# A change to a kernel

A Trainium2 kernel in Tile for eight cores. Each change is traced through the code before it is run; then its result is given, and at the end why.

## The inputs

From the reference program:

~~~python
kernel_name = 'mk_decoder_preln_d1_seqx_r4_683c66'
~~~

The reference program's inputs, by name, type and shape, before any split over the cores:

~~~text
x: bfloat16 [32, 128, 256]
ctx_1024: bfloat16 [32, 128, 256]
L0_attn_Wq: bfloat16 [256, 256]
L0_attn_bq: bfloat16 [256]
L0_attn_Wk: bfloat16 [256, 256]
L0_attn_bk: bfloat16 [256]
L0_attn_Wv: bfloat16 [256, 256]
L0_attn_bv: bfloat16 [256]
L0_attn_Wo: bfloat16 [256, 256]
L0_attn_bo: bfloat16 [256]
L0_xattn_Wq: bfloat16 [256, 256]
L0_xattn_Wk: bfloat16 [256, 256]
L0_xattn_Wv: bfloat16 [256, 256]
L0_ffn_w1_w: bfloat16 [1024, 256]
L0_ffn_w1_s: bfloat16 [1024]
L0_ffn_w2_w: bfloat16 [1024, 256]
L0_ffn_w2_s: bfloat16 [1024]
L0_ffn_h1_w: bfloat16 [1024, 1024]
L0_ffn_h1_s: bfloat16 [1024]
L0_ffn_h2_w: bfloat16 [1024, 1024]
L0_ffn_h2_s: bfloat16 [1024]
L0_ffn_w3_w: bfloat16 [256, 1024]
L0_ffn_w3_s: bfloat16 [256]
~~~

## The kernel

This version passes the check below. Parts that the changes do not touch are left out, as marked.

~~~python
from contextlib import ExitStack
from concourse import mybir
F32 = mybir.dt.float32
BF16 = mybir.dt.bfloat16
ACT = mybir.ActivationFunctionType
ALU = mybir.AluOpType
AX = mybir.AxisListType
ENG = mybir.EngineType
GROUPS = [list(range(8))]
EIGHT = ("core_a", "core_b", "hbm")
NB = 4
CARRY = 2
LOW, HIGH = 1e-20, 1e20
def input_shard_spec():
    rows = (EIGHT, None)
    vec = (EIGHT,)
    return {
        "x": (EIGHT, None, None),
        "ctx_1024": (EIGHT, None, None),
        "L0_ffn_w1_w": rows,
        "L0_ffn_w2_w": rows,
        "L0_ffn_h1_w": rows,
        "L0_ffn_h2_w": rows,
        "L0_ffn_w3_w": rows,
        "L0_ffn_w1_s": vec,
        "L0_ffn_w2_s": vec,
        "L0_ffn_h1_s": vec,
        "L0_ffn_h2_s": vec,
        "L0_ffn_w3_s": vec,
    }
ON_DVE = {
    ("aT", 2), ("aT", 3), ("cT", 1), ("cT", 2), ("fw", 0), ("fw", 2), ("kT", 1), ("kT", 2), ("q2", 1), ("q2", 2),
    ("v2", 1), ("xT1", 1), ("xT1", 2), "xWv",
}
MASKS = ["ddps", "dppp", "dppp", "dppp"]
X2_POOL = {0, 1}
GATE_POOL = {(0, 0), (0, 2), (1, 0), (1, 2)}
V_BIAS = ["e", "e", "e", "p"]
ODD_ACT = {0, 3}
SPLIT = {0}
SEQUENCE = [
    2, 4, 3, 0, 47, 48, 49, 5, 50, 1, 7, 6, 9, 51, 8, 119, 52, 53, 120, 121, 10, 188, 54, 122, 189, 58, 190, 55, 62,
    123, 191, 59, 56, 124, 63, 60, 112, 57, 40, 61, 13, 41, 192, 64, 125, 14, 65, 193, 113, 69, 130, 219, 66, 126,
    68, 70, 67, 42, 131, 71, 150, 44, 72, 19, 73, 74, 43, 75, 194, 81, 20, 127, 17, 76, 77, 195, 25, 18, 128, 11,
    196, 129, 15, 78, 12, 132, 16, 133, 21, 197, 136, 117, 45, 138, 22, 137, 26, 140, 46, 134, 79, 139, 199, 118,
    80, 198, 23, 135, 141, 30, 200, 82, 27, 24, 201, 83, 202, 142, 143, 84, 144, 250, 207, 114, 28, 145, 85, 181,
    146, 205, 86, 147, 87, 116, 115, 148, 251, 208, 182, 149, 88, 186, 203, 209, 206, 29, 151, 89, 187, 252, 152,
    204, 90, 183, 253, 153, 91, 254, 184, 255, 92, 154, 210, 211, 256, 155, 212, 257, 213, 93, 185, 156, 214, 258,
    31, 215, 95, 259, 157, 260, 94, 216, 158, 32, 159, 217, 98, 99, 96, 218, 160, 33, 261, 97, 220, 161, 289, 262,
    100, 221, 263, 101, 162, 102, 268, 103, 163, 34, 264, 222, 104, 269, 35, 164, 167, 223, 270, 36, 224, 265, 105,
    168, 225, 106, 166, 107, 266, 108, 165, 226, 267, 169, 109, 170, 227, 37, 171, 110, 228, 271, 172, 38, 111, 272,
    229, 173, 273, 279, 321, 275, 230, 274, 335, 174, 322, 324, 326, 276, 323, 336, 175, 277, 331, 39, 325, 337,
    327, 176, 280, 281, 338, 282, 332, 231, 278, 328, 329, 339, 333, 235, 330, 334, 283, 234, 344, 284, 177, 285,
    233, 340, 232, 178, 341, 286, 236, 237, 342, 287, 238, 343, 239, 345, 288, 240, 241, 346, 242, 347, 243, 290,
    348, 349, 244, 291, 245, 350, 292, 246, 351, 293, 294, 247, 295, 352, 248, 179, 296, 354, 249, 353, 297, 355,
    298, 180, 356, 299, 378, 300, 357, 379, 369, 380, 358, 374, 381, 370, 372, 411, 371, 375, 359, 373, 376, 412,
    364, 377, 413, 360, 365, 414, 367, 415, 361, 366, 407, 362, 416, 368, 301, 363, 417, 408, 419, 303, 418, 409,
    382, 410, 387, 423, 302, 424, 420, 304, 428, 421, 305, 429, 422, 425, 306, 307, 308, 388, 383, 384, 385, 309,
    389, 386, 310, 320, 390, 311, 426, 312, 430, 313, 391, 431, 314, 427, 315, 392, 316, 432, 438, 317, 393, 394,
    395, 318, 433, 396, 434, 319, 459, 463, 460, 451, 461, 464, 455, 462, 452, 435, 453, 456, 439, 457, 454, 440,
    465, 441, 466, 458, 472, 442, 473, 474, 397, 398, 399, 400, 467, 401, 468, 469, 470, 402, 471, 403, 436, 404,
    477, 405, 437, 478, 406, 443, 444, 475, 445, 482, 446, 476, 483, 447, 479, 480, 484, 481, 448, 485, 449, 492,
    486, 450, 487, 488, 493, 489, 494, 490, 495, 491, 496,
]
class Bank:
    def __init__(self, kind, dtype=F32):
        self.kind, self.dtype = kind, dtype
        self.rels, self.slot, self.t = 0, None, None
    def __getitem__(self, k):
        return self.t[k]
class Op:
    def __init__(self, eng, cost, fn, deps, acq, rel, table, rows):
        self.eng, self.cost, self.fn, self.deps = eng, cost, fn, deps
        self.acq, self.rel, self.table, self.rows = acq, rel, table, rows
        self.end, self.weight = None, 0.8 if rows else 1.0
class Clock:
    TICK, START = 8192 / 2.4, 8650
    def __init__(self):
        self.columns = [0.0] * 64
    def pace(self, t):
        k = min(int((t + self.START) / self.TICK), 63)
        if self.columns[k - 1] < 3060:
            return 1.625
        return 1.0 if self.columns[k - 2] >= 3060 else 0.8125
    def count(self, t0, t1, columns):
        for k in range(64):
            lo, hi = max(t0, k * self.TICK - self.START), min(t1, (k + 1) * self.TICK - self.START)
            if hi > lo:
                self.columns[k] += columns * (hi - lo) / (t1 - t0)
class Plan:
    KINDS = {"mm": (0, 1, 2, 3), "f": (2, 3, 0, 1), "s": (4, 5, 6, 7)}
    def __init__(self, idle):
        self.ops = []
        self.idle = idle
    def op(self, eng, cost, fn, deps=(), acq=(), rel=(), table=None, rows=False):
        o = Op(eng, cost, fn, [d for d in deps if d is not None], list(acq), list(rel), table, rows)
        for b in o.rel:
            b.rels += 1
        self.ops.append(o)
        return o
    def replay(self):
        free = list(range(8))
        for o in self.ops:
            for b in o.acq:
                b.slot = free.pop(0)
            o.fn()
            for b in o.rel:
                b.rels -= 1
                if b.rels == 0:
                    free.append(b.slot)
    def at(self, t):
        o = Op("X", 0, None, [], [], [], None, False)
        o.end = t
        return o
    def order(self, sequence):
        free = {e: 0.0 for e in ("PE", "ACT", "DVE", "POOL", "WIRE")}
        slot_free = [0.0] * 8
        table, rows = "exp", False
        s_left = sum(1 for o in self.ops if any(b.kind == "s" for b in o.acq))
        out, clock = [], Clock()
        for i in sequence:
            o = self.ops[i]
            t, pick = max(free[o.eng], self.after(o)), []
            for b in o.acq:
                allowed = self.KINDS[b.kind] + (self.KINDS["s"] if b.kind == "f" and s_left == 0 else ())
                pick.append(min((i for i in allowed if i not in pick), key=lambda i: slot_free[i]))
                t = max(t, slot_free[pick[-1]] + 190)
            assert t < float("inf"), "no bank"
            cost = o.cost
            if o.eng == "PE":
                begun = max(free["PE"], 700)
                pace = clock.pace(begun)
                n = int((t - begun - 50) / 107 if pace > 1.5 else (t - begun - 100) * 0.85 / 66)
                unused = [i for i in range(8) if slot_free[i] <= begun]
                if n > 0 and unused:
                    out.append(lambda n=n, i=unused[0]: self.idle(i, n))
                    clock.count(begun, begun + n * 66 * pace, n * 128)
                cost = o.cost * clock.pace(t)
                clock.count(t, t + cost, o.cost * 1.94 * o.weight)
                if o.rows != rows:
                    cost += 108
                rows = o.rows
            if o.table and o.table != table:
                cost += 1283
                table = o.table
            o.end = t + cost
            free[o.eng] = o.end
            for b, i in zip(o.acq, pick):
                b.slot, b.done = i, 0.0
                slot_free[i] = float("inf")
# ... lines 151 to 159 left out
    def after(o):
        t = 0.0
        for d in o.deps:
            if d.eng != o.eng:
                t = max(t, d.end + (0 if d.eng == "X" else 350 if d.eng == "WIRE" or o.eng == "WIRE" else 190))
            elif o.eng not in ("PE", "WIRE"):
                t = max(t, d.end + 125)
        return t
def kernel(tc, ins, outs):
# ... lines 169 to 172 left out
    def idle(slot, n):
        t = pp.tile([128, 512], F32, name="idle", tag=f"p{slot}", bufs=1)
        for _ in range(n):
            pe.matmul(t[:, 0:128], lhsT=zeros["w"][:], rhs=zeros["w"][:], start=True, stop=True)
    plan = Plan(idle)
    into = [plan]
    def op(*a, **k):
        return into[-1].op(*a, **k)
    with ExitStack() as stack:
# ... lines 182 to 184 left out
        def single(shape, dtype, name):
            return cp.tile(shape, dtype, name=name)
        def psum(b):
            n = 512 if b.dtype == F32 else 1024
            b.t = pp.tile([128, n], b.dtype, name=f"ps{b.slot}", tag=f"p{b.slot}", bufs=1)
        class Buf:
            def __init__(self, shape, dtype, name, bufs):
                self.args = (shape, dtype, name, bufs)
                self.t = None
            def __getitem__(self, k):
                if self.t is None:
                    shape, dtype, name, bufs = self.args
                    self.t = wp.tile(shape, dtype, name=name, bufs=bufs)
                return self.t[k]
# ... lines 199 to 217 left out
        def load_w(eng, n, t):
            wnat[n] = single([128, 2, 256], BF16, n)
            eng.dma_start(out=wnat[n][:], in_=ins["L0_" + n].rearrange("(m p) i -> p m i", p=128))
            came[n] = plan.at(t)
        def load_ffn(eng, n, p, when):
            t = single([p, ins["L0_ffn_" + n + "_w"].shape[1]], BF16, n + "n")
            s = single([p, 1], BF16, n + "s")
            eng.dma_start(out=t[:], in_=ins["L0_ffn_" + n + "_w"][:, :])
            eng.dma_start(out=s[:], in_=ins["L0_ffn_" + n + "_s"][:].unsqueeze(1))
            nat[n] = (t, s)
            came[n] = plan.at(when)
# ... lines 229 to 259 left out
        v1 = [single([128, 16, 17], BF16, f"v1_{b}") for b in range(NB)]
        v2 = [single([128, 16, 17], BF16, f"v2_{b}") for b in range(NB)]
        recs = single([128, NB, 16], F32, "recs")
        def mk_band():
            pool.memset(band[:], 0.0)
            pool.affine_select(out=band[:], in_=band[:], compare_op=ALU.not_equal, fill=1.0,
                               base=0, pattern=[[-32, 4], [-16, 2], [-1, 16]], channel_multiplier=1)
        def mk_par():
            dve.tensor_reduce(out=par[:], in_=band[:].rearrange("p j a d -> p a j d"), axis=AX.XY, op=ALU.add)
            dve.tensor_scalar(out=parq[:], in0=par[:], scalar1=0.25, scalar2=None, op0=ALU.mult)
        def mk_causal():
            pool.memset(causal[:], 1.0)
            pool.affine_select(out=causal[:], in_=causal[:], compare_op=ALU.is_ge, fill=0.0,
                               base=0, pattern=[[0, 4], [1, 128]], channel_multiplier=-1)
        def mk_ones():
            for t in v1 + v2:
                pool.memset(t[:, :, 16:17], 1.0)
            pool.memset(y[CARRY][:, 256:], 0.0)
# ... lines 278 to 282 left out
        def evac(key, n, dst, src, deps, rel, half=False):
            if key in ON_DVE:
                cost = (n / 1.92 if half else n / 0.96) + 66
                return op("DVE", cost, lambda: dve.tensor_copy(out=dst(), in_=src()), deps, rel=rel)
            return op("ACT", n / 1.2 + 51, lambda: act.copy(out=dst(), in_=src()), deps, rel=rel)
        def flat(t):
            return t.rearrange("p a b -> p (a b)")
        def prep(n, key):
            wT[n] = single([128, 2, 256], BF16, n + "T")
            b = Bank("mm", BF16)
            def mm():
                psum(b)
                for kb in range(2):
                    for mb in range(2):
                        c = kb * 256 + mb * 128
                        pe.transpose(b[:, c : c + 128], wnat[n][:, mb, kb * 128 : kb * 128 + 128], ident[:])
            t = op("PE", 264, mm, [came[n]], acq=[b])
            wready[n] = evac(key, 512, lambda: flat(wT[n][:]), lambda: b[:, 0:512], [t], [b], True)
# ... lines 301 to 321 left out
        def open_link():
            link["cc"] = stack.enter_context(
                tc.collective(replica_groups=GROUPS, shared_outs=[d for d, _ in shared], sems=len(shared) - 3))
        def send(i):
            cc = link["cc"]
            d, s = shared[i]
            inc = cc.remote_dma_broadcast_einops(d, s, remote_sem=cc.sems[i], repeat="R p f -> S p R f")
            cc.wait_inc(cc.sems[i], inc, acquire=[d])
        c_link = op("POOL", 200, open_link)
        def scaled(n, extra=None):
            t, s = nat[n]
            def f():
                if extra is None:
                    dve.tensor_scalar(out=t[:], in0=t[:], scalar1=s[:], scalar2=None, op0=ALU.mult)
                else:
                    dve.tensor_scalar(out=t[:], in0=t[:], scalar1=s[:], scalar2=extra, op0=ALU.mult, op1=ALU.mult)
            return t, op("DVE", 129 + t.shape[1] * 0.261, f, [came[n]])
        def ffn_weight(i):
            b = Bank("mm", BF16)
            if i == 0:
                srcs = [scaled("w1", 0.5), scaled("w2")]
                def mm():
                    psum(b)
                    for w, (o, _) in enumerate(srcs):
                        for kb in range(2):
                            c = (w * 2 + kb) * 128
                            pe.transpose(b[:, c : c + 128], o[:, kb * 128 : kb * 128 + 128], ident[:])
                cols, dst = 512, shared[0][1]
            else:
                srcs = [scaled(("h1", "h2", "w3")[i - 1])]
                p = 32 if i == 3 else 128
                cols, dst = 8 * p, shared[i][1]
                def mm():
                    psum(b)
                    for kb in range(8):
                        pe.transpose(b[:, kb * p : kb * p + p], srcs[0][0][:, kb * 128 : kb * 128 + 128], ident[0:p, 0:p])
            t = op("PE", (264, 528, 528, 200)[i], mm, [o for _, o in srcs], acq=[b])
            e = evac(("fw", i), cols, lambda: dst, lambda: b[:, 0:cols], [t], [b], True)
            g = op("POOL", 100, lambda: send(i), [e, c_link])
            landed.append(op("WIRE", cols * 5.69, lambda: None, [g]))
        x1 = single([128, NB, 256], F32, "x1")
        x2 = single([128, NB, 256], F32, "x2")
        kT = single([128, NB, 2, 2, 128], BF16, "kT")
        x3T = single([128, NB, 2, 128], BF16, "x3T")
        def heads(t):
            return t.rearrange("p (h d) -> p h d", h=16)
        def layernorm(src, deps, cost=323):
            st = Buf([128, 6], F32, "st", 4)
            mv = Buf([128, 2], F32, "mv", 4)
            ve = Buf([128, 1], F32, "ve", 4)
            rs = Buf([128, 1], F32, "rs", 4)
            xn = Buf([128, 256], BF16, "xn", 4)
            def stats():
                dve.bn_stats(out=st[:], in_=src)
            def aggr():
                dve.bn_aggr(out=mv[:], in_=st[:])
            def eps():
                dve.tensor_scalar(out=ve[:], in0=mv[:, 1:2], scalar1=1e-5, scalar2=None, op0=ALU.add)
            def rstd():
                pool.tensor_tensor(out=rs[:], in0=ve[:], in1=halfneg[:], op=ALU.pow)
            def norm():
                dve.tensor_scalar(out=xn[:], in0=src, scalar1=mv[:, 0:1], scalar2=rs[:],
                                  op0=ALU.subtract, op1=ALU.mult)
            a = op("DVE", 335, stats, deps)
            a = op("DVE", 75, aggr, [a])
            a = op("DVE", 70, eps, [a])
            r = op("POOL", 505, rstd, [a])
            return xn, op("DVE", cost, norm, [r])
        def flip(src, ready, dst, key):
            b = Bank("mm", BF16)
            def mm():
                psum(b)
                for kb in range(2):
                    pe.transpose(b[:, kb * 128 : kb * 128 + 128], src[:, kb * 128 : kb * 128 + 128], ident[:])
            t = op("PE", 130, mm, ready, acq=[b])
            return evac(key, 256, dst, lambda: b[:, 0:256], [t], [b], True)
        def tok_major(ps, xT, w, bi=None):
            for kb in range(2):
                pe.matmul(ps[:, 0:256], lhsT=xT[:, kb, :], rhs=wT[w][:, kb, :],
                          start=(kb == 0), stop=(kb == 1 and bi is None))
            if bi is not None:
                pe.matmul(ps[:, 0:256], lhsT=ones[:], rhs=bias[:, bi, :], start=False, stop=True)
        def chan_major(ps, col, xT, w, bi=None):
            for mb in range(2):
                dst = ps[:, col + mb * 128 : col + mb * 128 + 128]
                for kb in range(2):
                    pe.matmul(dst, lhsT=w(kb, mb), rhs=xT[:, kb, :],
                              start=(kb == 0), stop=(kb == 1 and bi is None))
                if bi is not None:
                    pe.matmul(dst, lhsT=bias[:, bi, mb * 128 : mb * 128 + 128], rhs=ones[:], start=False, stop=True)
        def plain(n):
            return lambda kb, mb: wT[n][:, kb, mb * 128 : mb * 128 + 128]
        def ctx_side(b):
            cT = Buf([128, 2, 128], BF16, "cT", 3)
            f = flip(ctx_bf[:, b, :], [came["ctx"]], lambda: flat(cT[:]), ("cT", b))
            bk, bv = Bank("mm"), Bank("mm")
            def mk():
                psum(bk)
                chan_major(bk, 0, cT, plain("xattn_Wk"))
            def even():
                (dve.tensor_scalar_mul if ("kT", b) in ON_DVE else act.mul)(flat(kT[:, b, 0]), bk[:, 0:256], 0.25)
            def odd():
                if ("kT1", b) in ON_DVE:
                    dve.tensor_scalar(out=flat(kT[:, b, 1]), in0=bk[:, 0:256], scalar1=parq[:, 1:2], scalar2=None, op0=ALU.mult)
                else:
                    act.mul(out=flat(kT[:, b, 1]), in_=bk[:, 0:256], mul=parq[:, 1:2])
            def mv():
                psum(bv)
                tok_major(bv, cT, "xattn_Wv")
            t = op("PE", 264, mk, [f, wready["xattn_Wk"]], acq=[bk])
            k = [op("DVE", 335, even, [t], rel=[bk]) if ("kT", b) in ON_DVE
                 else op("ACT", 264, even, [t], rel=[bk]),
                 op("DVE", 394, odd, [t, c_par], rel=[bk]) if ("kT1", b) in ON_DVE
                 else op("ACT", 357, odd, [t, c_par], rel=[bk])]
            t = op("PE", 264, mv, [f, wready["xattn_Wv"]], acq=[bv])
            v = evac(("v2", b), 256, lambda: v2[b][:, :, 0:16], lambda: heads(bv[:, 0:256]), [t, c_ones], [bv])
            return k, v
        def pv(pts, ready, extra, v):
            o = Bank("mm")
            def mm(j, first):
                def fn():
                    if first:
                        psum(o)
                    for blk in range(2):
                        for pr in range(2):
                            h, c = blk * 8 + j * 2 + pr, (blk * 2 + pr) * 128
                            pe.matmul(o[:, h * 17 : h * 17 + 17], lhsT=pts[j][:, c : c + 128],
                                      rhs=v[:, h, :], start=True, stop=True)
                return fn
            ts = []
            for i, j in enumerate(ready):
                ts.append(op("PE", 86, mm(j, i == 0), [ready[j], extra] + ts[-1:], acq=[o] if i == 0 else ()))
                ts[-1].weight = 0.42
            return o, ts[-1]
        def hv(o):
            return o[:, 0:272].rearrange("p (h e) -> p h e", e=17)
        def attn1(b):
            xn, r = layernorm(x_bf[:, b, :], [came["x"][b]], 256)
            xT = Buf([128, 2, 128], BF16, "xT", 4)
            f = flip(xn, [r], lambda: flat(xT[:]), ("xT1", b))
            sv = Bank("mm")
            e = Buf([128, 4, 128], BF16, "e", 2)
            qk = Buf([128, 4, 128], BF16, "qk", 3)
            qm = Buf([128, 2, 128], BF16, "qm", 3)
            def mv():
                psum(sv)
                tok_major(sv, xT, "attn_Wv", 2 if V_BIAS[b] == "e" else None)
            def vadd(eng, src):
                return lambda: eng.tensor_tensor(out=v1[b][:, :, 0:16], in0=heads(src()), in1=heads(bv[:]), op=ALU.add)
            ph = []
            for blks in [(0,), (1,)] if b in SPLIT else [(0, 1)]:
                n, q = len(blks), Bank("mm")
                part = slice(blks[0], 4, 1 if n == 2 else 2)
                qpart = slice(blks[0], blks[0] + n)
                def mqk(q=q, blks=blks):
                    psum(q)
                    for i, (w, bi) in enumerate((("attn_Wq", 0), ("attn_Wk", 1))):
                        for m, blk in enumerate(blks):
                            c = (i * len(blks) + m) * 128
                            for kb in range(2):
                                pe.matmul(q[:, c : c + 128], lhsT=plain(w)(kb, blk), rhs=xT[:, kb, :], start=(kb == 0), stop=False)
                            pe.matmul(q[:, c : c + 128], lhsT=bias[:, bi, blk * 128 : blk * 128 + 128], rhs=ones[:],
                                      start=False, stop=True)
                def ex(q=q, n=n, part=part):
                    act.activation(out=e[:, part, :], in_=q[:, 0 : n * 256].rearrange("p (a b) -> p a b", b=128),
                                   func=ACT.Exp, bias=minus[:])
                def phi(q=q, n=n, part=part):
                    dve.scalar_tensor_tensor(out=qk[:, part, :], in0=e[:, part, :], scalar=1.0,
                                             in1=q[:, 0 : n * 256].rearrange("p (a b) -> p a b", b=128),
                                             op0=ALU.min, op1=ALU.max)
                def odd(qpart=qpart):
                    if b in ODD_ACT:
                        act.mul(out=qm[:, qpart, :], in_=qk[:, qpart, :], mul=par[:, 1:2])
                    else:
                        dve.tensor_scalar(out=qm[:, qpart, :], in0=qk[:, qpart, :], scalar1=par[:, 1:2],
                                          scalar2=None, op0=ALU.mult)
                t = op("PE", 396 * n, mqk, [f, wready["attn_Wq"], wready["attn_Wk"], came["bias"]], acq=[q])
                x = op("ACT", n * 256 / 1.2 + 144, ex, [t], table="exp")
                u = op("DVE", n * 256 / 0.96 + 68, phi, [x], rel=[q])
                ph.append(op("ACT", n * 107 + 186, odd, [u, c_par]) if b in ODD_ACT
                          else op("DVE", n * 35 + 127, odd, [u, c_par]))
            t = op("PE", 393 if V_BIAS[b] == "e" else 264, mv, [f, wready["attn_Wv"]], acq=[sv])
            if V_BIAS[b] == "e":
                vr = evac(("v1", b), 256, lambda: v1[b][:, :, 0:16], lambda: heads(sv[:, 0:256]), [t, c_ones], [sv])
            elif V_BIAS[b] == "v":
                vr = op("DVE", 335, vadd(dve, lambda: sv[:, 0:256]), [t, c_ones, came["bo"]], rel=[sv])
            else:
                vb = Buf([128, 256], BF16, "vb", 2)
                vr = evac(("v1", b), 256, lambda: vb[:], lambda: sv[:, 0:256], [t], [sv])
                vr = op("POOL", 623, vadd(pool, lambda: vb[:]), [vr, c_ones, came["bo"]])
            sb = [Bank("s") for j in range(4)]
            def ms(blk):
                def fn():
                    for p in range(2):
                        for j in range(4):
                            if blk == 0 and p == 0:
                                psum(sb[j])
                            g = slice(32 * j, 32 * j + (32 if p else 16))
                            c = (blk * 2 + p) * 128
                            pe.matmul(sb[j][:, c : c + 128], lhsT=qk[g, 2 + blk, :],
                                      rhs=qm[g, blk, :] if p else qk[g, blk, :], start=True, stop=True)
                return fn
            t = op("PE", 132, ms(0), [ph[0]], acq=sb, rows=True)
            t = op("PE", 132, ms(1), [t, ph[-1]], rows=True)
            pts = [Buf([128, 4, 128], BF16, "pt", 12) for j in range(4)]
            def on_dve(j):
                return lambda: dve.tensor_tensor(out=flat(pts[j][:]), in0=sb[j][:], in1=flat(causal[:]), op=ALU.mult)
            def on_act(j):
                return lambda: act.copy(out=flat(pts[j][:]), in_=sb[j][:])
            def on_sbuf(j):
                return lambda: dve.tensor_tensor(out=flat(pts[j][:]), in0=flat(pts[j][:]), in1=flat(causal[:]), op=ALU.mult)
            def on_pool(j):
                return lambda: pool.affine_select(out=pts[j][:], in_=pts[j][:], compare_op=ALU.is_ge, fill=0.0,
                                                  base=0, pattern=[[0, 4], [1, 128]], channel_multiplier=-1)
            done = {}
            for how in "pds":
                for j in range(4):
                    if MASKS[b][j] != how:
                        continue
                    if how == "d":
                        done[j] = op("DVE", 602, on_dve(j), [t, c_causal], rel=[sb[j]])
                        continue
                    c = op("ACT", 478, on_act(j), [t], rel=[sb[j]])
                    if how == "p":
                        done[j] = op("POOL", 579, on_pool(j), [c])
                    else:
                        done[j] = op("DVE", 335, on_sbuf(j), [c, c_causal])
            ranks = sorted(range(4), key=lambda j: "dps".index(MASKS[b][j]))
            done = {j: done[j] for j in ranks}
            class Flat:
                def __init__(self, p):
                    self.p = p
                def __getitem__(self, k):
                    return flat(self.p[:])[k]
            o, t = pv([Flat(p) for p in pts], done, vr, v1[b])
            den = Buf([128, 16, 1], F32, "den", 2)
            rec = Buf([128, 16, 1], F32, "rec", 2)
            ao = Buf([128, 256], BF16, "ao", 3)
            def floor():
                dve.tensor_scalar(out=den[:], in0=hv(o)[:, :, 16:17], scalar1=1e-6, scalar2=None, op0=ALU.add)
            def inv():
                dve.reciprocal(out=rec[:], in_=den[:])
            def norm():
                dve.tensor_tensor(out=heads(ao[:]), in0=hv(o)[:, :, 0:16],
                                  in1=rec[:].broadcast_to([128, 16, 16]), op=ALU.mult)
            n = op("DVE", 81, floor, [t])
            n = op("DVE", 169, inv, [n])
            n = op("DVE", 335, norm, [n], rel=[o])
            aT = Buf([128, 2, 128], BF16, "aT", 3)
            f = flip(ao, [n], lambda: flat(aT[:]), ("aT", b))
            w = Bank("mm")
            def mo():
                psum(w)
                tok_major(w, aT, "attn_Wo")
            xr = op("POOL", 623, lambda: pool.tensor_tensor(out=x1[:, b, :], in0=x_bf[:, b, :], in1=bo[:], op=ALU.add),
                    [r, came["bo"]])
            t = op("PE", 264, mo, [f, wready["attn_Wo"]], acq=[w])
            return op("DVE", 335, lambda: dve.tensor_tensor(out=x1[:, b, :], in0=w[:, 0:256], in1=x1[:, b, :], op=ALU.add),
                      [t, xr], rel=[w])
        summed = []
        def plain_scores(b, q, deps):
            ab = [Bank("s") for j in range(4)]
            pts = [Buf([128, 512], BF16, "pt2", 8) for j in range(4)]
            def scores():
                for s in range(4):
                    for j in range(4):
                        if s == 0:
                            psum(ab[j])
                        g = slice(32 * j, 32 * j + (32 if s % 2 else 16))
                        pe.matmul(ab[j][:, s * 128 : s * 128 + 128], lhsT=kT[g, b, s % 2, s // 2, :],
                                  rhs=q[g, s // 2, :], start=True, stop=True)
            def ex(j):
                return lambda: act.activation(out=pts[j][:], in_=ab[j][:], func=ACT.Exp)
            u = op("PE", 264, scores, deps, acq=ab, rows=True)
            return pts, {j: op("ACT", 478, ex(j), [u], rel=[ab[j]], table="exp") for j in range(4)}
        def shifted_scores(esel, negm):
            def f(b, q, deps):
                sb = [Bank("s") for j in range(4)]
                def ml(blk):
                    def fn():
                        for p in range(2):
                            for j in range(4):
                                if blk == 0 and p == 0:
                                    psum(sb[j])
                                g = slice(32 * j, 32 * j + (32 if p else 16))
                                c = (blk * 2 + p) * 128
                                pe.matmul(sb[j][:, c : c + 128], lhsT=q[g, blk, :], rhs=kT[g, b, p, blk, :], start=True, stop=True)
                    return fn
                t = op("PE", 132, ml(0), deps, acq=sb, rows=True)
                t = op("PE", 132, ml(1), [t], rows=True)
                ab = [Bank("s") for j in range(4)]
                pts = [Buf([128, 512], BF16, "pt2", 8) for j in range(4)]
                def cross(js, nm):
                    rows = slice(32 * js[0], 32 * js[-1] + 32)
                    def mx(j):
                        return lambda: dve.tensor_reduce(out=nm[:, j, 0:4], in_=sb[j][:].rearrange("p (s k) -> p s k", s=4),
                                                         axis=AX.X, op=ALU.max, negate=True)
                    tb = Bank("mm", BF16)
                    nmT = Buf([128, 128], BF16, "nmT", 3)
                    def mt():
                        psum(tb)
                        pe.transpose(tb[:, 0:128], flat(nm[:]), ident[:])
                    def scores():
                        for s in range(4):
                            for j in js:
                                if s == 0:
                                    psum(ab[j])
                                g = slice(32 * j, 32 * j + (32 if s % 2 else 16))
                                pe.matmul(ab[j][:, s * 128 : s * 128 + 128], lhsT=kT[g, b, s % 2, s // 2, :],
                                          rhs=q[g, s // 2, :], start=(s == 0), stop=False)
                    def shift():
                        for s in range(4):
                            for j in js:
                                g = slice(32 * j, 32 * j + 32)
                                pe.matmul(ab[j][:, s * 128 : s * 128 + 128], lhsT=esel[g, s, :], rhs=nmT[g, :],
                                          start=False, stop=(s == 3))
                    def ex(j):
                        return lambda: act.activation(out=pts[j][:], in_=ab[j][:], func=ACT.Exp)
                    m = [op("DVE", 598, mx(j), [t], rel=[sb[j]]) for j in js]
                    u = op("PE", 66, mt, m, acq=[tb])
                    nr = evac(("nmT", b), 128, lambda: nmT[rows, :], lambda: tb[rows, 0:128], [u], [tb], True)
                    u = op("PE", 264, scores, m, acq=[ab[j] for j in js], rows=True)
                    u = op("PE", 264, shift, [u, nr], rows=True)
                    return {j: op("ACT", 478, ex(j), [u], rel=[ab[j]], table="exp") for j in js}
                return pts, cross((0, 1, 2, 3), negm)
            return f
        def attn2(b, ready, kr, vr, scores):
            xn, r = layernorm(x1[:, b, :], [ready])
            xT = Buf([128, 2, 128], BF16, "xT", 4)
            f = flip(xn, [r], lambda: flat(xT[:]), ("xT2", b))
            qb = Bank("mm")
            q = Buf([128, 2, 128], BF16, "q2", 3)
            def mq():
                psum(qb)
                chan_major(qb, 0, xT, plain("xattn_Wq"))
            t = op("PE", 264, mq, [f, wready["xattn_Wq"]], acq=[qb])
            qr = evac(("q2", b), 256, lambda: flat(q[:]), lambda: qb[:, 0:256], [t], [qb])
            pts, done = scores(b, q, [qr] + kr)
            o, t = pv(pts, done, vr, v2[b])
            rec = recs[:, b, :].unsqueeze(2)
            ao = Buf([128, 256], F32, "ao2", 2)
            def inv():
                dve.reciprocal(out=rec, in_=hv(o)[:, :, 16:17])
            def norm():
                dve.tensor_tensor(out=heads(ao[:]), in0=hv(o)[:, :, 0:16],
                                  in1=rec.broadcast_to([128, 16, 16]), op=ALU.mult)
            def add():
                eng = pool if b in X2_POOL else dve
                eng.tensor_tensor(out=x2[:, b, :], in0=ao[:], in1=x1[:, b, :], op=ALU.add)
            n = op("DVE", 165, inv, [t])
            summed.append(n)
            n = op("DVE", 335, norm, [n], rel=[o])
            n = (op("POOL", 650, add, [n]) if b in X2_POOL
                 else op("DVE", 335, add, [n]))
            xn, r = layernorm(x2[:, b, :], [n])
            return flip(xn, [r], lambda: flat(x3T[:, b]), ("x3T", b))
        outv = out.rearrange("(r b) s d -> b s r d", r=8)
        hidden = [[single([128, 8, 128], BF16, f"h{n}{b}") for n in "AB"] for b in range(2)]
        def ffn(b, ready, yb, last, sent):
            hA, hB = hidden[b % 2]
            hC = hA
            def silu(m0):
                ps = Bank("f")
                g = Buf([128, 2, 128], F32, "g", 3)
                t = Buf([128, 2, 128], F32, "t", 3)
                def mm():
                    psum(ps)
                    for i in range(2):
                        for w in range(2):
                            c = (w * 2 + i) * 128
                            for kb in range(2):
                                pe.matmul(ps[:, c : c + 128], lhsT=fa[:, m0 + i, w, kb, :], rhs=x3T[:, b, kb, :],
                                          start=(kb == 0), stop=(kb == 1))
                def half():
                    dve.scalar_tensor_tensor(out=flat(t[:]), in0=flat(g[:]), scalar=1.0, in1=ps[:, 0:256],
                                             op0=ALU.add, op1=ALU.mult)
                def gate():
                    dve.tensor_tensor(out=flat(hA[:, m0 : m0 + 2, :]), in0=ps[:, 256:512], in1=flat(t[:]), op=ALU.mult)
                def up():
                    act.copy(out=flat(u[:]), in_=ps[:, 256:512])
                def gate_pool():
                    pool.tensor_tensor(out=flat(hA[:, m0 : m0 + 2, :]), in0=flat(u[:]), in1=flat(t[:]), op=ALU.mult)
                a = op("PE", 528, mm, [ready, landed[0]], acq=[ps])
                h = op("ACT", 264, lambda: act.activation(out=flat(g[:]), in_=ps[:, 0:256], func=ACT.Tanh), [a])
                h = op("DVE", 335, half, [h], rel=[ps])
                if (b, m0) in GATE_POOL:
                    u = Buf([128, 2, 128], F32, "u", 3)
                    c = op("ACT", 264, up, [a], rel=[ps])
                    return op("POOL", 650, gate_pool, [h, c])
                return op("DVE", 335, gate, [h], rel=[ps])
            def layer(wa, src, deps, dst, there):
                done = []
                for m0 in (0, 4):
                    ps = Bank("f")
                    def mm(k0, ps=ps, m0=m0):
                        def fn():
                            if k0 == 0:
                                psum(ps)
                            for i in range(4):
                                for kb in (k0, k0 + 1):
                                    pe.matmul(ps[:, i * 128 : i * 128 + 128], lhsT=wa[:, m0 + i, kb, :], rhs=src[:, kb, :],
                                              start=(kb == 0 and i == 0), stop=(kb == 7 and i == 3))
                        return fn
                    def gelu(ps=ps, m0=m0):
                        act.activation(out=flat(dst[:, m0 : m0 + 4, :]), in_=ps[:], func=ACT.Gelu)
                    t = None
                    for i in range(4):
                        t = op("PE", 528, mm(2 * i), [t, deps[i], there], acq=[ps] if i == 0 else ())
                    done.append(op("ACT", 478, gelu, [t], rel=[ps], table="gelu"))
                return [done[0], done[0], done[1], done[1]]
            d = [silu(m0) for m0 in range(0, 8, 2)]
            d = layer(h1a, hA, d, hB, landed[1])
            d = layer(h2a, hB, d, hC, landed[2])
            for i, (c0, c1) in enumerate(last):
                ps = Bank("f")
                def mm(k0, k1, ps=ps, c0=c0, c1=c1):
                    def fn():
                        if k0 == 0:
                            psum(ps)
                        for kb in range(k0, k1):
                            pe.matmul(ps[:, 0 : c1 - c0], lhsT=hC[:, kb, :], rhs=w3a[:, c0 // 32 : c1 // 32, kb, :],
                                      start=(kb == 0), stop=(kb == 7))
                    return fn
                def add(ps=ps, c0=c0, c1=c1):
                    dve.tensor_tensor(out=yb[:, c0:c1], in0=ps[:, 0 : c1 - c0], in1=x2[:, b, c0:c1], op=ALU.add)
# ... lines 747 to 751 left out
        def check():
            low = wp.tile([128, NB, 16], F32, name="low", bufs=1)
            both = wp.tile([128, NB, 16], F32, name="both", bufs=1)
            dve.tensor_scalar(out=flat(low[:]), in0=flat(recs[:]), scalar1=LOW, scalar2=None, op0=ALU.is_ge)
            dve.scalar_tensor_tensor(out=flat(both[:]), in0=flat(recs[:]), scalar=HIGH, in1=flat(low[:]),
                                     op0=ALU.is_le, op1=ALU.mult)
            dve.tensor_reduce(out=y[CARRY][:, 256:257], in_=flat(both[:]), axis=AX.X, op=ALU.min)
        def verdict(arrived):
            ok = Buf([128, 1], BF16, "ok", 1)
            ps = Bank("f")
            safe = single([1, 1], mybir.dt.int32, "safe")
            def least():
                dve.tensor_reduce(out=ok[:], in_=every[CARRY][:, :, 256], axis=AX.X, op=ALU.min)
            def total():
                psum(ps)
                pe.matmul(ps[0:1, 0:1], lhsT=ok[:], rhs=ones[:, 0:1], start=True, stop=True)
            def keep():
                dve.tensor_copy(out=safe[:], in_=ps[0:1, 0:1])
# ... lines 770 to 777 left out
        prep("xattn_Wk", "xWk")
        prep("xattn_Wv", "xWv")
        prep("xattn_Wq", "xWq")
        for i in range(4):
# ... lines 782 to 789 left out
            def sent(i, n, t):
                def give():
                    send(4 + b + i)
                    if b < NB - 1 or i == 1:
                        sp.dma_start(out=outv[b], in_=every[b][:, :, 0:256])
                g = op("POOL", 100, give, [t] + before[-1:] + ([checked] if b == CARRY else []))
                before.append(g)
                w = op("WIRE", n * 5.69, lambda: None, [g])
                w
                if b == CARRY:
                    verdict(w)
# ... lines 801 to 828 left out
~~~

## The check

Each version is built for the chip and then run in the instruction-level simulator with its race detector on. The run must end, and the outputs must be finite and agree with the reference within bounds. A version can fail by a data race, a semaphore race, a deadlock, NaN or inf, wrong values, a read of memory that it has not written, or a refusal by the build. The simulator fills memory that was never written with NaN and refuses most reads of bytes that still belong to an earlier tile. Tile gives a tile its slot at its first write; tiles of one tag take their slots in the order in which the code first writes them, while other ready work may be reordered; a deadlock over slots is found when the kernel is built. The race detector takes semaphore waits and drains, with what follows from them, as order. Queue order serves between TensorE's matmuls and transposes, except in the row-tile case below; on another engine it does not order a compute instruction's write after an earlier compute instruction's read, whatever the distance. It also counts as data races, when nothing orders them, two engines on one PSUM bank and 32-partition quadrant, reads included; two matmuls from different row tiles of one tiling mode into one bank and quadrant; and two Pool instructions in which different Q7 cores both read or both write the same 16 partitions, the cores being counted from each operand's start partition. A wait on an engine's compute instruction covers its earlier compute instructions. Most reads of SBUF or PSUM bytes last written under another tensor's name are refused, padding included.

## Change 1, to the kernel above

~~~diff
--- before.py
+++ after.py
@@ -29,38 +29,37 @@
         "L0_ffn_w3_s": vec,
     }
 ON_DVE = {
-    ("aT", 2), ("aT", 3), ("cT", 1), ("cT", 2), ("fw", 0), ("fw", 2), ("kT", 1), ("kT", 2), ("q2", 1), ("q2", 2),
-    ("v2", 1), ("xT1", 1), ("xT1", 2), "xWv",
+    ("cT", 3), ("fw", 2), ("fw", 3), ("kT1", 3), ("x3T", 0), ("xT1", 2), ("xT2", 2), "Wv",
 }
-MASKS = ["ddps", "dppp", "dppp", "dppp"]
-X2_POOL = {0, 1}
-GATE_POOL = {(0, 0), (0, 2), (1, 0), (1, 2)}
-V_BIAS = ["e", "e", "e", "p"]
-ODD_ACT = {0, 3}
+MASKS = ["ddsp", "dddp", "dddp", "ddpp"]
+X2_POOL = {0, 2, 3}
+GATE_POOL = set()
+V_BIAS = ["e", "v", "v", "v"]
+ODD_ACT = {1, 2, 3}
 SPLIT = {0}
 SEQUENCE = [
-    2, 4, 3, 0, 47, 48, 49, 5, 50, 1, 7, 6, 9, 51, 8, 119, 52, 53, 120, 121, 10, 188, 54, 122, 189, 58, 190, 55, 62,
-    123, 191, 59, 56, 124, 63, 60, 112, 57, 40, 61, 13, 41, 192, 64, 125, 14, 65, 193, 113, 69, 130, 219, 66, 126,
-    68, 70, 67, 42, 131, 71, 150, 44, 72, 19, 73, 74, 43, 75, 194, 81, 20, 127, 17, 76, 77, 195, 25, 18, 128, 11,
-    196, 129, 15, 78, 12, 132, 16, 133, 21, 197, 136, 117, 45, 138, 22, 137, 26, 140, 46, 134, 79, 139, 199, 118,
-    80, 198, 23, 135, 141, 30, 200, 82, 27, 24, 201, 83, 202, 142, 143, 84, 144, 250, 207, 114, 28, 145, 85, 181,
-    146, 205, 86, 147, 87, 116, 115, 148, 251, 208, 182, 149, 88, 186, 203, 209, 206, 29, 151, 89, 187, 252, 152,
-    204, 90, 183, 253, 153, 91, 254, 184, 255, 92, 154, 210, 211, 256, 155, 212, 257, 213, 93, 185, 156, 214, 258,
-    31, 215, 95, 259, 157, 260, 94, 216, 158, 32, 159, 217, 98, 99, 96, 218, 160, 33, 261, 97, 220, 161, 289, 262,
-    100, 221, 263, 101, 162, 102, 268, 103, 163, 34, 264, 222, 104, 269, 35, 164, 167, 223, 270, 36, 224, 265, 105,
-    168, 225, 106, 166, 107, 266, 108, 165, 226, 267, 169, 109, 170, 227, 37, 171, 110, 228, 271, 172, 38, 111, 272,
-    229, 173, 273, 279, 321, 275, 230, 274, 335, 174, 322, 324, 326, 276, 323, 336, 175, 277, 331, 39, 325, 337,
-    327, 176, 280, 281, 338, 282, 332, 231, 278, 328, 329, 339, 333, 235, 330, 334, 283, 234, 344, 284, 177, 285,
-    233, 340, 232, 178, 341, 286, 236, 237, 342, 287, 238, 343, 239, 345, 288, 240, 241, 346, 242, 347, 243, 290,
-    348, 349, 244, 291, 245, 350, 292, 246, 351, 293, 294, 247, 295, 352, 248, 179, 296, 354, 249, 353, 297, 355,
-    298, 180, 356, 299, 378, 300, 357, 379, 369, 380, 358, 374, 381, 370, 372, 411, 371, 375, 359, 373, 376, 412,
-    364, 377, 413, 360, 365, 414, 367, 415, 361, 366, 407, 362, 416, 368, 301, 363, 417, 408, 419, 303, 418, 409,
-    382, 410, 387, 423, 302, 424, 420, 304, 428, 421, 305, 429, 422, 425, 306, 307, 308, 388, 383, 384, 385, 309,
-    389, 386, 310, 320, 390, 311, 426, 312, 430, 313, 391, 431, 314, 427, 315, 392, 316, 432, 438, 317, 393, 394,
-    395, 318, 433, 396, 434, 319, 459, 463, 460, 451, 461, 464, 455, 462, 452, 435, 453, 456, 439, 457, 454, 440,
-    465, 441, 466, 458, 472, 442, 473, 474, 397, 398, 399, 400, 467, 401, 468, 469, 470, 402, 471, 403, 436, 404,
-    477, 405, 437, 478, 406, 443, 444, 475, 445, 482, 446, 476, 483, 447, 479, 480, 484, 481, 448, 485, 449, 492,
-    486, 450, 487, 488, 493, 489, 494, 490, 495, 491, 496,
+    2, 4, 3, 0, 47, 48, 49, 5, 50, 1, 7, 6, 9, 51, 8, 119, 52, 53, 120, 121, 186, 54, 122, 10, 58, 187, 55, 62, 123,
+    59, 188, 56, 124, 63, 189, 60, 125, 179, 112, 57, 180, 61, 246, 64, 113, 247, 65, 126, 190, 66, 69, 148, 130,
+    68, 215, 127, 191, 40, 192, 70, 67, 128, 72, 73, 41, 81, 74, 71, 15, 129, 20, 11, 25, 75, 132, 12, 76, 133, 77,
+    134, 137, 26, 16, 78, 135, 138, 27, 79, 193, 131, 136, 80, 17, 28, 82, 253, 18, 29, 45, 83, 194, 254, 13, 84,
+    139, 140, 46, 255, 141, 142, 85, 195, 14, 256, 197, 143, 86, 42, 198, 196, 87, 114, 257, 44, 144, 199, 283, 43,
+    258, 145, 115, 200, 88, 259, 146, 204, 116, 89, 260, 90, 203, 147, 201, 91, 205, 149, 92, 206, 202, 207, 150,
+    261, 208, 93, 30, 209, 151, 96, 264, 210, 117, 152, 211, 94, 153, 265, 154, 97, 212, 98, 262, 95, 213, 214, 19,
+    99, 155, 263, 100, 101, 21, 102, 118, 216, 103, 22, 266, 267, 217, 184, 270, 23, 272, 104, 31, 268, 24, 218,
+    156, 271, 251, 105, 157, 252, 219, 269, 106, 158, 220, 185, 107, 273, 248, 159, 108, 181, 249, 250, 274, 182,
+    221, 160, 109, 183, 275, 276, 163, 222, 277, 110, 278, 161, 111, 223, 279, 327, 224, 164, 280, 225, 32, 328,
+    315, 226, 329, 319, 33, 316, 330, 162, 34, 323, 317, 320, 281, 318, 227, 324, 321, 282, 336, 231, 322, 325, 331,
+    229, 326, 228, 165, 166, 167, 35, 168, 332, 230, 169, 36, 170, 333, 171, 334, 172, 284, 37, 335, 173, 337, 38,
+    174, 285, 175, 338, 286, 339, 39, 176, 287, 232, 288, 177, 340, 233, 346, 289, 178, 347, 290, 348, 291, 349,
+    292, 234, 235, 293, 350, 236, 360, 237, 294, 364, 361, 238, 341, 362, 365, 342, 363, 366, 343, 367, 356, 239,
+    344, 240, 357, 241, 242, 368, 358, 345, 295, 243, 369, 351, 359, 296, 370, 244, 377, 371, 352, 378, 245, 353,
+    298, 379, 354, 297, 397, 355, 299, 401, 398, 380, 399, 402, 405, 403, 381, 372, 404, 400, 373, 413, 406, 374,
+    407, 375, 408, 414, 376, 300, 301, 302, 303, 387, 304, 314, 388, 305, 389, 306, 390, 409, 307, 391, 382, 308,
+    410, 309, 310, 383, 411, 418, 412, 311, 419, 415, 420, 421, 312, 384, 422, 385, 313, 445, 386, 449, 446, 441,
+    447, 450, 392, 451, 442, 393, 452, 443, 453, 448, 444, 416, 454, 394, 462, 455, 417, 395, 463, 456, 396, 464,
+    465, 423, 466, 457, 458, 459, 460, 428, 461, 429, 467, 430, 431, 424, 432, 425, 426, 472, 427, 473, 433, 434,
+    468, 435, 469, 436, 470, 437, 474, 471, 475, 482, 476, 477, 438, 439, 440, 478, 483, 479, 484, 480, 485, 481,
+    486,
 ]
 class Bank:
     def __init__(self, kind, dtype=F32):
@@ -412,7 +411,7 @@
         def plain(n):
             return lambda kb, mb: wT[n][:, kb, mb * 128 : mb * 128 + 128]
         def ctx_side(b):
-            cT = Buf([128, 2, 128], BF16, "cT", 3)
+            cT = Buf([128, 2, 128], BF16, "cT", 4)
             f = flip(ctx_bf[:, b, :], [came["ctx"]], lambda: flat(cT[:]), ("cT", b))
             bk, bv = Bank("mm"), Bank("mm")
             def mk():
@@ -457,12 +456,12 @@
             return o[:, 0:272].rearrange("p (h e) -> p h e", e=17)
         def attn1(b):
             xn, r = layernorm(x_bf[:, b, :], [came["x"][b]], 256)
-            xT = Buf([128, 2, 128], BF16, "xT", 4)
+            xT = Buf([128, 2, 128], BF16, "xT", 6)
             f = flip(xn, [r], lambda: flat(xT[:]), ("xT1", b))
             sv = Bank("mm")
             e = Buf([128, 4, 128], BF16, "e", 2)
-            qk = Buf([128, 4, 128], BF16, "qk", 3)
-            qm = Buf([128, 2, 128], BF16, "qm", 3)
+            qk = Buf([128, 4, 128], BF16, "qk", 4)
+            qm = Buf([128, 2, 128], BF16, "qm", 4)
             def mv():
                 psum(sv)
                 tok_major(sv, xT, "attn_Wv", 2 if V_BIAS[b] == "e" else None)
@@ -556,7 +555,7 @@
             o, t = pv([Flat(p) for p in pts], done, vr, v1[b])
             den = Buf([128, 16, 1], F32, "den", 2)
             rec = Buf([128, 16, 1], F32, "rec", 2)
-            ao = Buf([128, 256], BF16, "ao", 3)
+            ao = Buf([128, 256], BF16, "ao", 4)
             def floor():
                 dve.tensor_scalar(out=den[:], in0=hv(o)[:, :, 16:17], scalar1=1e-6, scalar2=None, op0=ALU.add)
             def inv():
@@ -567,7 +566,7 @@
             n = op("DVE", 81, floor, [t])
             n = op("DVE", 169, inv, [n])
             n = op("DVE", 335, norm, [n], rel=[o])
-            aT = Buf([128, 2, 128], BF16, "aT", 3)
+            aT = Buf([128, 2, 128], BF16, "aT", 4)
             f = flip(ao, [n], lambda: flat(aT[:]), ("aT", b))
             w = Bank("mm")
             def mo():
@@ -647,10 +646,10 @@
             return f
         def attn2(b, ready, kr, vr, scores):
             xn, r = layernorm(x1[:, b, :], [ready])
-            xT = Buf([128, 2, 128], BF16, "xT", 4)
+            xT = Buf([128, 2, 128], BF16, "xT", 6)
             f = flip(xn, [r], lambda: flat(xT[:]), ("xT2", b))
             qb = Bank("mm")
-            q = Buf([128, 2, 128], BF16, "q2", 3)
+            q = Buf([128, 2, 128], BF16, "q2", 4)
             def mq():
                 psum(qb)
                 chan_major(qb, 0, xT, plain("xattn_Wq"))
~~~

### Trace

1. The hunks, in order.
 - `ON_DVE` moves evacuations between ScalarE and VectorE.
 - `MASKS`, `V_BIAS`, `GATE_POOL`, `X2_POOL` and `ODD_ACT` choose other closures, so the count of ops changes.
 - `SEQUENCE` is replaced. It fixes issue order, bank choice and first-write order.
 - `cT` goes 3→4, `xT` 4→6 (two sites), `qk`, `qm`, `ao`, `aT` and `q2` 3→4.

2. Do the indices of the new `SEQUENCE` fit the new op list? The old list ends at 496.
 - Masks cost one op for "d" and two for "p" or "s". Old: 6+7+7+7=27. New: 6+5+5+6=22.
 - V bias: the old "p" took two ops and "v" takes one, so -1.
 - Four pool gates each drop the `up` op, so -4.
 - 496-10=486, which is the last index.

3. The numbering from printed lines and counts:
 - band, par, causal, ones and link are 0-4. Preps are 5-18. FFN weights are 19-24, 25-29, 30-34, 35-39. Ctx 0 is 40-46.
 - attn1/attn2/next ctx: 47-83, 84-111, 112-118; 119-150, 151-178, 179-185; 186-217, 218-245, 246-252; 253-285, 286-313.
 - check is 314. ffn 0 is 315-355, ffn 1 356-396, ffn 2 397-437, verdict 438-440, ffn 3 441-486.
 The total closes on 486, although parts of `ffn` and `verdict` are left out.

4. Is the sequence topological? `after` adds to `d.end`, which is None for an unscheduled op on another engine, so a wrong order between engines would stop the build.
 - b=0 masks: act 66, pool 67, d 68 and 69, s 70 then 71. The PV order is "dps", so 72 (j0), 73 (j1), 74 (j3, needs 67), 75 (j2, needs 71). The sequence has `70, 67, 128, 72, 73, 41, 81, 74, 71, ... 75`.
 - b=1: 130 precedes 131, which precedes 139. b=2: 197 then 198. b=3: 264 then 265.
 - `check` (314) follows 304, the last `inv`.
 These hold at the points tried.

5. Are the 0-3 banks ever oversubscribed (`assert t < float("inf"), "no bank"`)? The holders, counted by hand:
 - Start: 5, 7, release by 6, 9, release by 8, 52, release by 53, 54, release by 10, 58, 62: three held at most.
 - Middle: 126, 130, 191, 40 make four, then 192 and 128 release before 72. Next 130, the o bank of 72, 15 and 11 make four; 12 releases before 26. Later 193, 45, 13, 139 make four; 46, 195 and 14 release before 197 and 42.
 - Then 260, 206, 264, 117 make four; 265 and 212 release before 98. 184, 31, 156, 251 make four; 157 and 252 release before 158.
 - 31, 274, 223 and 327 make four; 224 and 280 release before 225. 319, 323 and 281 with 315 make four; 318 and 282 release before 336. 356, 368, 351: 359 releases before 244 and 377.
 - Late: 413, 445, 449 and 441 may all be held when 392 is issued. 392 is an "f" bank, and after 295 no "s" acquisition is left, so `self.KINDS["s"] if b.kind == "f" and s_left == 0` opens 4-7. The last "mm" acquisition, 312, comes earlier, with at most 413, 382, 418 beside it.
 No point runs out.

6. The "s" banks need all four free at 64, 132, 199, 93, 266, 160, 227, 295. Before each stand the previous releases: 66/68/69/70, 134/136-138, 201/203-205, 94-97, 268/270/272/273, 161-164, 228-231. In particular 95 precedes 266, and 162 precedes 227. They are free each time.

7. Can SBUF slots deadlock? It is enough that a tile that takes the slot of an earlier one is first written after that one's last read in issue order.
 - In `SEQUENCE`, `cT`, `qk`, `qm`, `ao`, `aT`, `q2`: four tiles, four slots, no reuse.
 - `xT`: the first writes are 53, 125, 192, 259, 90, 157, 224, 292. 224 reuses b0's slot (last read 62) and 292 b1's (130), both long past.
 - `e`, two slots: 55, 127, 194, 261. 60 ends the first before 194.
 - `pt`, twelve: the b3 tiles take b0's slots after 75.
 - `pt2`, eight: 231, 229, 228, 230 come after 98-101; 298, 297 and the rest after 165-168.
 - `ao2`, two: 237 after 104, 305 after 171. `den`/`rec`: 210 after 78, 278 after 145.
 - `xn`/`mv`, four: 85 follows 51, 152 follows 123, 219 follows 190, 106 follows 257; the later ones likewise.
 - `g`/`t`, three: 324 follows 329, and 325 follows 330. In ffn 2, 399, 403 and 407 are in the same manner.
 No reuse points backwards.

8. Singles: could a write be issued before an older read of the same bytes? `hidden[b % 2]` is shared by ffn 0 and 2. The last reads for ffn 0 are 351, 352; the first ffn 2 gates, 404 and 400, come after. For ffn 1 and 3, the reads are 392, 393; the first gates 452 and 448 come after 393. Inside one ffn, `hC = hA`, but every second-layer half takes `deps[i]` from both halves of the first, so `hA` has been read.

9. New paths. `vadd(dve, ...)` has one PSUM input, `sv`, and one SBUF input, `bv`, which the passing "p" path read with the same `came["bo"]`. `tok_major` with `bi` None still sets stop at kb=1, and adding the bias later gives the same value. `c_ones` writes column 16, and the add writes 0:16. `on_sbuf` works in place on identical ranges with both inputs at partition 0. With `GATE_POOL` empty, `u` is never assigned and `up`, `gate_pool` are never called.

10. Does kT on two engines collide? For b=3, `even` is ScalarE and `odd` VectorE on the one bank `bk`. The Trainium skill says ScalarE and VectorE reads of one bank and quadrant collide, so order is needed; Tile serializes any same-bank pair of two engines within a tensor. `parq[:, 1:2]` is a legal [P,1] scalar, and `odd` waits for `c_par`.

11. Sends: now 28 (`send(1)`) precedes 23 (`send(0)`), reversed from before. Is that an error? Each uses its own `shared[i]` and `cc.sems[i]`, each waits with its own `inc`, and all eight cores run the same program. `c_link` (4) comes first. The two y sends of b=3 stay chained by `before[-1:]`. `shared` is left out, so the semaphore layout is not checked further.

12. Space: added 512 (`cT`) +1024 (`xT`) +1024 (`qk`) +512×4 (`qm`, `ao`, `aT`, `q2`) = 4608 bytes. `vb` (1024) and `u` (3072) are no longer allocated, so the net is +512. The total cannot be formed, and the growth is small.

13. Weighing: no fault followed from a printed line. The riskiest new access is the reuse of `hA` by ffn 2 and 3 under the new order, closed by 352 before 404 and 393 before 452. What stays open is the hidden part of `order`, `ffn` and `verdict`, and the swapped sends. A pass is the forecast.

Verdict before the run: it passes the check (chance of passing: 87 in 100).

### Result

The version passed the check.

## Why change 1 passed

A near version deadlocked:

~~~text
concourse.bass_interp.DeadlockException: Deadlock detected!
Tile cT_444 (needed by I-445, InstTensorCopy from kernel.py::286) is waiting for a slot of tag 'cT' (without tag= or offset=, a tile's tag is its name) of pool 'work' (bufs=3); all of that tag's slots are held by cT_357, cT_375, cT_377.
Tile ps1_455 (needed by I-456, InstMatmult from kernel.py::297) is waiting for a slot of tag 'p1' of pool 'ps' (bufs=1); all of that tag's slots are held by ps1_418.
If the tiles on a line above must be live at the same time, raise bufs= for their tag or give some of them another tag.
[cut]
~~~

From that version to this one:

~~~diff
--- before.py
+++ after.py
@@ -412,5 +412,5 @@
             return lambda kb, mb: wT[n][:, kb, mb * 128 : mb * 128 + 128]
         def ctx_side(b):
-            cT = Buf([128, 2, 128], BF16, "cT", 3)
+            cT = Buf([128, 2, 128], BF16, "cT", 4)
             f = flip(ctx_bf[:, b, :], [came["ctx"]], lambda: flat(cT[:]), ("cT", b))
             bk, bv = Bank("mm"), Bank("mm")
@@ -457,10 +457,10 @@
         def attn1(b):
             xn, r = layernorm(x_bf[:, b, :], [came["x"][b]], 256)
-            xT = Buf([128, 2, 128], BF16, "xT", 4)
+            xT = Buf([128, 2, 128], BF16, "xT", 6)
             f = flip(xn, [r], lambda: flat(xT[:]), ("xT1", b))
             sv = Bank("mm")
             e = Buf([128, 4, 128], BF16, "e", 2)
-            qk = Buf([128, 4, 128], BF16, "qk", 3)
-            qm = Buf([128, 2, 128], BF16, "qm", 3)
+            qk = Buf([128, 4, 128], BF16, "qk", 4)
+            qm = Buf([128, 2, 128], BF16, "qm", 4)
             def mv():
                 psum(sv)
@@ -556,5 +556,5 @@
             den = Buf([128, 16, 1], F32, "den", 2)
             rec = Buf([128, 16, 1], F32, "rec", 2)
-            ao = Buf([128, 256], BF16, "ao", 3)
+            ao = Buf([128, 256], BF16, "ao", 4)
             def floor():
                 dve.tensor_scalar(out=den[:], in0=hv(o)[:, :, 16:17], scalar1=1e-6, scalar2=None, op0=ALU.add)
@@ -567,5 +567,5 @@
             n = op("DVE", 169, inv, [n])
             n = op("DVE", 335, norm, [n], rel=[o])
-            aT = Buf([128, 2, 128], BF16, "aT", 3)
+            aT = Buf([128, 2, 128], BF16, "aT", 4)
             f = flip(ao, [n], lambda: flat(aT[:]), ("aT", b))
             w = Bank("mm")
@@ -647,8 +647,8 @@
         def attn2(b, ready, kr, vr, scores):
             xn, r = layernorm(x1[:, b, :], [ready])
-            xT = Buf([128, 2, 128], BF16, "xT", 4)
+            xT = Buf([128, 2, 128], BF16, "xT", 6)
             f = flip(xn, [r], lambda: flat(xT[:]), ("xT2", b))
             qb = Bank("mm")
-            q = Buf([128, 2, 128], BF16, "q2", 3)
+            q = Buf([128, 2, 128], BF16, "q2", 4)
             def mq():
                 psum(qb)
~~~

The place that could most easily have broken is the `cT` pool. The new `SEQUENCE` issues the four context copies as 180, 113, 247 and only then 41 (context blocks 2, 1, 3, 0).

No matmul reading the first three (181 and 184, 114 and 117, 248 and 251) comes before 41. Block 0's own reads, 45 and 42, also come first among all of them. So four `cT` tiles must be live at once, and `cT = Buf([128, 2, 128], BF16, "cT", 4)` gives exactly four slots.

With three, copy 41 waits for a slot that only later TensorE matmuls can free, while TensorE's earlier work waits for 41. The message says this: `cT_444` waits, all slots are held by `cT_357`, `cT_375`, `cT_377` (likely 180, 113 and 247). Its second line, `ps1_455` behind `ps1_418`, is likely prep transpose 15 waiting for the bank of flip 40, which 41 would release.

The deciding rule, from the message, is that a tile waits when all slots of its tag are held. Under the old order three slots sufficed: 41 came before 113, and 42 and 45 freed block 0's slot before a fourth copy.

The printed lines of the message name none of the other raised tags. By the issue order their old counts would have sufficed, since each reused slot's last read still comes before the next first write; no run raises `cT` alone. A build deadlock gives no program, so nothing reached a chip.

The trace in hindsight. The forecast was right. Step 7 decided it: "four tiles, four slots, no reuse" is true of `cT` and closes the risk, though the step did not notice that the order 180, 113, 247, 41 makes all four live together.

The counts recomputed hold: 27 to 22 mask ops, 486 as the last index, and 4608 bytes added against 4096 dropped.

Steps 3 and 8 leaned partly on left-out lines of `ffn`, notably for 351, 352, 392 and 393. The pass settles, for the simulator only, the reversed sends 28 and 23 and the doubt over the hidden part of `order`.

To carry over. When a new issue order changes which block's tile is written first, list the first writes of each tag against the reads that free them, and count the tiles live together against `bufs`; here `cT` needed four.
